# A change to a kernel

A Trainium2 kernel in raw Bass. Each change is traced through the code before it is run; then its result is given, and at the end why.

## The inputs

The reference program's inputs, by name, type and shape:

~~~text
x: float32 [2, 1024, 256]
ctx_768: float32 [2, 77, 192]
L0_xattn_Wq: float32 [256, 1024]
L0_xattn_Wk: float32 [192, 1024]
L0_xattn_Wv: float32 [192, 1024]
L0_xattn_Wo: float32 [1024, 256]
L0_xattn_bo: float32 [256]
L0_ffn_Ws1: float32 [256, 128]
L0_ffn_Ws2: float32 [128, 256]
L0_ffn_W1: float32 [8, 256, 128]
L0_ffn_W2: float32 [8, 128, 256]
L0_ffn_Wr: float32 [256, 8]
~~~

## The kernel

This version passes the check below. Parts that the changes do not touch are left out, as marked.

~~~python
from contextlib import ExitStack
import concourse.bass as bass
from concourse import mybir
from concourse.alu_op_type import AluOpType as ALU
F32 = mybir.dt.float32
F32R = mybir.dt.float32r
I32 = mybir.dt.int32
ACT = mybir.ActivationFunctionType
X = mybir.AxisListType.X
P = 128
# ... lines 11 to 24 stand in the diff
    KC = -(-HK // P)
# ... lines 26 to 38 stand in the diff
    HO = LO + P
    assert PB == 512 and HO + P == 1024
    with ExitStack() as ctx:
        def sb(name, shape, dt=F32):
            return ctx.enter_context(nc.sbuf_tensor(name, shape, dt))
        def psum(name, shape):
# ... lines 45 to 59 stand in the diff
        u_lo = sb("u_lo", [P, B, KC, D], F32R)
        bo_sb = sb("bo_sb", [P, D])
        wsr_sb = sb("wsr_sb", [P, DCH, NL])
        wsr_c = sb("wsr_c", [P, DCH, NL])
        ws2_sb = sb("ws2_sb", [P, D])
        ws2_hi = sb("ws2_hi", [P, D], F32R)
# ... lines 66 to 74 stand in the diff
        x_sb = sb("x_sb", [P, TILES, D])
        xt_sb = sb("xt_sb", [P, DCH, B, TQ])
# ... lines 77 to 84 stand in the diff
        probs = sb("probs", [P, 2, KC * P])
        pt_hi = sb("pt_hi", [P, KC * P + P], F32R)
        pt_lo = sb("pt_lo", [P, KC * P + P], F32R)
        g_sb = sb("g_sb", [P, D])
# ... lines 89 to 118 left out
        xn = x_sb[:, 0, :]
        xnt = x_sb[:, 1, :].rearrange("p (c n) -> p c n", c=DCH)
        hr = xt_flat[:, 0:E * P].rearrange("p (e n) -> p e n", e=E)
        s_ps = psum("s_ps", [P, 4, 512])
        g_ps = psum("g_ps", [P, 1024])
        o_ps = psum("o_ps", [P, 512])
        f_ps = psum("f_ps", [P, 512])
# ... lines 126 to 133 stand in the diff
        x_in = [sem(f"x_in{i}") for i in range(4)]
        y_out = sem("y_out")
        w12_in = sem("w12_in")
        const_ready = sem("const_ready")
        fill_ready = sem("fill_ready")
        wmean_ready = sem("wmean_ready")
        ws2hi_ready, ws2lo_ready = sem("ws2hi_ready"), sem("ws2lo_ready")
# ... lines 141 to 148 stand in the diff
        ahi_ready = sem("ahi_ready")
        alo_ready = sem("alo_ready")
        wsr_ready = sem("wsr_ready")
        u_ready = [sem(f"u_ready{b}") for b in range(B)]
        uhi_ready = [sem(f"uhi_ready{b}") for b in range(B)]
        ulo_ready = [sem(f"ulo_ready{b}") for b in range(B)]
        ulast_ready = sem("ulast_ready")
        ulasthi_ready = sem("ulasthi_ready")
        ulastlo_ready = sem("ulastlo_ready")
        bn1_done, mv1_done, var1_done = sem("bn1_done"), sem("mv1_done"), sem("var1_done")
        rstd1_done = sem("rstd1_done")
# ... lines 160 to 162 left out
        exp_done = sem("exp_done")
# ... lines 164 to 192 left out
        def hidden_units(t):
            return o_ps[:, 0:P] if isinstance(t, int) and t == TILES - 1 else f_ps[:, D:D + FE]
        x_rows = x.rearrange("b (n p) d -> p n b d", p=P)
        out_rows = out.rearrange("b (n p) d -> p n b d", p=P)
        xt_rows = x_t.rearrange("(c p) (b n) -> p c b n", p=P, b=B)
        y_pairs = y_sb[:, :, :].rearrange("p (n b) d -> p n b d", b=B)
        x_pairs = x_sb[:, :, :].rearrange("p (n b) d -> p n b d", b=B)
        NB = TQ // P
        GB = NB // 4
        def pairs(eng, first, last, step):
            with eng.Fori(first // 2, last // 2) as j:
                for par in range(2):
                    step(2 * j + par, par)
# ... lines 206 to 221 stand in the diff
            def load_x_t(i):
                for c in range(DCH):
                    sp.dma_start(xt_sb[:, c, :, i * GB * P:(i + 1) * GB * P],
                                 xt_rows[:, c, :, i * GB * P:(i + 1) * GB * P]).then_inc(xt_in[i], 16)
            def load_x(i):
# ... lines 227 to 234 stand in the diff
            sp.dma_start(ws2_sb[:, :], ws2).then_inc(ws2_in, 16)
            for i in range(1, 4):
                load_x_t(i)
                load_x(i)
            def keep_x1(k):
                sp.wait_ge(x1_ready, 2 * k + 2)
                sp.dma_start(x1_sb[:, bass.ds(2 * k, 2), :], x1_tr[:, :, :]).then_inc(x1_kept, 16)
            def store(k):
                sp.wait_ge(y_ready, 2 * k + 2)
                sp.dma_start(out_rows[:, k, :, :], y_sb[:, bass.ds(2 * k, 2), :]).then_inc(y_out, 16)
            keep_x1(0)
            with sp.Fori(1, NB) as k:
                keep_x1(k)
                store(k - 1)
            for b in range(B):
                sp.wait_ge(y_ready, 2 * (NB - 1) + b + 1)
                sp.dma_start(out_rows[:, NB - 1, b, :], y_sb[:, 2 * (NB - 1) + b, :]).then_inc(y_out, 16)
            sp.wait_ge(y_out, 16 * (NB + 1))
            sp.wait_ge(gs, GATE_STEPS)
            any_open = sp.value_load(flag[0:1, 0:1], min_val=0, max_val=1)
            with sp.If(any_open > 0):
                sp.dma_start(w1_sb[:, :, :, :].rearrange("p e c f -> p (e c) f"),
                             w1.rearrange("e (c p) f -> p (e c) f", p=P)).then_inc(w12_in, 16)
                sp.dma_start(w2_sb[:, :, :], w2.rearrange("e p d -> p e d")).then_inc(w12_in, 16)
                with sp.Fori(0, NB) as k:
                    sp.wait_ge(r_acc, 2 * k + 2)
                    sp.dma_start(out_rows[:, k, :, :], y_sb[:, bass.ds(2 * k, 2), :]).then_inc(r_out, 16)
                sp.wait_ge(r_out, 16 * NB)
# ... lines 263 to 283 stand in the diff
                    mm.then_inc(a_ready, 1)
            def three(out_ap, hi, lo, rhs_hi, rhs_lo, first, last):
# ... lines 286 to 307 stand in the diff
                for half, c in parts:
                    if isinstance(t, int) and t == 0 and c == 0:
                        pe.wait_ge(alo_ready, (half + 1) * H // 2)
                    cols = slice(half * HALF, (half + 1) * HALF)
                    mm = three(s_ps[:, 2 * par + half, 0:HALF], xt_hi[:, par, c, :], xt_lo[:, par, c, :],
                               a_hi[:, c, par, cols], a_lo[:, c, par, cols], c == 0, c == DCH - 1)
                if parts[-1] == (1, 1):
                    mm.then_inc(s_ready, 1)
            def transposes(t, par):
                if live(t, TILES):
                    pe.wait_ge(probs_ready, 2 * t + 1)
                    for c in range(KC):
                        if (c + 1) * P > HALF and c * P <= HALF:
                            pe.wait_ge(probs_ready, 2 * t + 2)
                        to = pt_bank(t, par, c) if c < KC - 1 else g_ps[:, LO:LO + P]
                        mm = pe.transpose(to, probs[:, par, c * P:(c + 1) * P], ident[:, :])
                        if c == KC - 2 or (late(t) and c == 1):
                            mm.then_inc(pt_done, 1)
                if live(t - 2, TILES):
                    pe.wait_ge(h2_ready, t - 1)
                    mm = pe.transpose(g_ps[:, HO:HO + P], h2[:, par, :], ident[:, :])
                return mm
            def transposes_x1(t, par, mm):
                if live(t - 1, TILES):
                    pe.wait_ge(x1_ready, t)
                    for c in range(DCH):
                        mm = pe.transpose(g_ps[:, XO + c * P:XO + (c + 1) * P],
                                          x1_tr[:, 1 - par, c * P:(c + 1) * P], ident[:, :])
                mm.then_inc(g_done, 1)
            def ffn_rows(t):
                pe.wait_ge(ptlo_last, t + 1)
                return three(f_ps[:, 0:D], pt_hi[:, KC * P:], pt_lo[:, KC * P:], ws2_hi[:, :], ws2_lo[:, :], True, True)
            def ffn(t, par):
                pe.wait_ge(g_ready, t)
                if not isinstance(t, int) or t >= 2:
                    pe.wait_ge(logits_done, t - 1)
                if not isinstance(t, int) or t >= 3:
                    pe.wait_ge(y_ready, t - 2)
                for c in range(DCH):
                    mm = pe.matmul(f_ps[:, D:D + NL], g_sb[:, c * P:(c + 1) * P], wsr_c[:, c, :],
                                   start=c == 0, stop=c == DCH - 1)
                if live(t - 2, TILES):
                    mm = ffn_rows(t)
# ... lines 351 to 360 stand in the diff
                        pe.wait_ge(ptlo_ready, pt_count(t, 1))
                    if c == KC - 1:
                        pe.wait_ge(ptlo_last, t + 1)
                    k = slice(0, P if c < KC - 1 else KLAST)
                    mm = three(o_ps[:, 0:D], pt_hi[k, c * P:(c + 1) * P], pt_lo[k, c * P:(c + 1) * P],
                               u_hi[k, par, c, :], u_lo[k, par, c, :], c == 0, c == KC - 1)
                mm.then_inc(o_ready, 1)
            def step(t, par):
                mm = transposes(t, par)
                if live(t + 2, TILES) and live(t - 1, TILES):
                    scores(t + 2, par, ((0, 0),))
                    transposes_x1(t, par, mm)
                    scores(t + 2, par, ((0, 1), (1, 0), (1, 1)))
                else:
                    transposes_x1(t, par, mm)
                    if live(t + 2, TILES):
                        scores(t + 2, par)
                if live(t - 1, TILES):
                    ffn(t, par)
                attention(t, par)
            pe.wait_ge(fill_ready, 1)
            for _ in range(WARM_UP):
# ... lines 383 to 410 stand in the diff
            pairs(pe, 2, TILES - 2, step)
            def turned_hidden(to, x1_t):
                for c in range(DCH):
                    mm = pe.matmul(to, wsr_c[:, c, 0:FE], x1_t[:, c * P:(c + 1) * P], start=c == 0, stop=c == DCH - 1)
                mm.then_inc(f_ready, 1)
            def late_logits(t, x1_t):
                for c in range(DCH):
                    mm = pe.matmul(s_ps[:, 2 * (t % 2) + 1, 0:E], x1_t[:, c * P:(c + 1) * P], wsr_c[:, c, FE:NL],
                                   start=c == 0, stop=c == DCH - 1)
                mm.then_inc(last_logits, 1)
            def late_rows(t):
                pe.wait_ge(h2_ready, t + 1)
                pe.matmul(s_ps[:, 2 * (t % 2), 0:D], h2[:, t % 2, :], ws2_sb[:, :], start=True, stop=True).then_inc(last_ready, 1)
# ... lines 424 to 441 left out
            pe.matmul(o_ps[0:1, 0:1], gate_any[:, 0:1], mean_of[:, 0:1], start=True, stop=True).then_inc(gs, 1)
            pe.wait_ge(gs, GATE_STEPS)
            any_open = pe.value_load(flag[0:1, 0:1], min_val=0, max_val=1)
            with pe.If(any_open > 0):
                pe.wait_ge(w12_in, 32)
                with pe.Fori(0, TILES) as t:
                    pe.wait_ge(r_x, t + 1)
                    for c in range(DCH):
                        mm = pe.transpose(g_ps[:, c * P:(c + 1) * P], xn[:, c * P:(c + 1) * P], ident[:, :])
                    mm.then_inc(r_xt, 1)
                    pe.wait_ge(r_xtc, t + 1)
                    for e in range(E):
                        for c in range(DCH):
                            mm = pe.matmul(s_ps[:, e // 4, (e % 4) * P:(e % 4 + 1) * P], w1_sb[:, e, c, :], xnt[:, c, :],
                                           start=c == 0, stop=c == DCH - 1)
                    mm.then_inc(r_h, 1)
                    pe.wait_ge(r_hc, t + 1)
                    for e in range(E):
                        mm = pe.matmul(routed_banks[e // 2][:, (e % 2) * D:(e % 2 + 1) * D], hr[:, e, :], w2_sb[:, e, :],
                                       start=True, stop=True)
                    mm.then_inc(r_y, 1)
        @block.scalar
        def _(act):
            def copy_transposes(t, par):
                if late(t) and t < TILES:
                    for pair in range(2):
                        act.wait_ge(pt_done, pt_count(t, pair))
                        act.activation(pt_hi[:, 2 * pair * P:2 * (pair + 1) * P], (g_ps[:, 0:2 * P], s_ps[:, 2 * par, 0:2 * P])[pair],
                                       ACT.Copy).then_inc(pthi_ready, 1)
                elif live(t, TILES):
                    act.wait_ge(pt_done, t + 1)
                    act.activation(pt_hi[:, 0:PB], g_ps[:, 0:PB], ACT.Copy).then_inc(pthi_ready, 1)
                act.wait_ge(g_done, t + 1)
                if isinstance(t, int) and t == TILES:
                    act.activation(g_last[:, :], g_ps[:, XO:XO + D], ACT.Copy).then_inc(g_ready, 1)
                elif live(t - 1, TILES):
                    act.activation(g_sb[:, :], g_ps[:, XO:XO + D], ACT.Copy).then_inc(g_ready, 1)
                if live(t, TILES):
                    n = last_columns(t)
                    act.activation(pt_hi[:, PB:PB + n], g_ps[:, LO:LO + n], ACT.Copy).then_inc(pthi_last, 1)
            def exps(t, par, half):
# ... lines 483 to 489 left out
                e.then_inc(exp_done, 1)
# ... lines 491 to 493 left out
            def step(t, par):
                copy_transposes(t, par)
                if live(t + 1, TILES):
                    exps(t + 1, 1 - par, 1)
                if live(t - 1, TILES):
                    relu(t - 1, 1 - par)
                if live(t + 2, TILES):
                    exps(t + 2, par, 0)
            def hi_of_u(b, i, bank):
                act.wait_ge(u_ready[b], i + 1)
                act.activation(u_hi[:, b, 2 * i:2 * i + 2, :].rearrange("p c d -> p (c d)"), bank[:, :], ACT.Copy).then_inc(uhi_ready[b], 1)
            for g in range(H // 2):
# ... lines 506 to 539 stand in the diff
            for t in range(TILES - 2, TILES + 1):
                step(t, t % 2)
            act.wait_ge(gs, 3)
            act.activation(gap_e[:, :], gap_s[:, :], ACT.Exp).then_inc(gs, 1)
            act.wait_ge(gs, GATE_STEPS)
            any_open = act.value_load(flag[0:1, 0:1], min_val=0, max_val=1)
            with act.If(any_open > 0):
                with act.Fori(0, TILES) as t:
                    act.wait_ge(r_xt, t + 1)
                    act.activation(xnt, g_ps[:, 0:D].rearrange("p (c n) -> p c n", c=DCH), ACT.Copy).then_inc(r_xtc, 1)
# ... lines 550 to 554 left out
        def _(pool):
            def turned_x(t, par):
                if isinstance(t, int) and t % (2 * GB) == 0:
                    pool.wait_ge(xt_in[t // (2 * GB)], 32)
                if not isinstance(t, int) or t >= 2:
                    pool.wait_ge(s_ready, t - 1)
                src = xt_sb[:, :, par, bass.ds((t // 2) * P if isinstance(t, int) else block_col(t, par), P)]
                if isinstance(t, int) and t < 2:
                    pool.tensor_copy(xt_hi[:, par, :, :], src).then_inc(xthi_first, 1)
                    pool.wait_ge(xthi_first, t + 1)
                else:
                    pool.tensor_copy(xt_hi[:, par, :, :], src).then_inc(xthi_done, 1)
                    wait_apart(pool, xthi_done, t - 1)
                pool.tensor_tensor(xt_lo[:, par, :, :], src, xt_hi[:, par, :, :].bitcast(F32), ALU.subtract).then_inc(xt_ready, 1)
# ... lines 569 to 577 stand in the diff
                hs = slice(half * H // 2, (half + 1) * H // 2)
                pool.tensor_tensor(rows, rows, recip[:, par, hs].unsqueeze(2).broadcast_to([P, H // 2, TK]),
                                   ALU.mult).then_inc(probs_ready, 1)
            def step(t, par):
                normalise(t, par, 0)
                if isinstance(t, int) and t == 0:
                    normalise(t, par, 1)
                    turned_x(t + 2, par)
                else:
                    if live(t + 2, TILES):
                        turned_x(t + 2, par)
                    normalise(t, par, 1)
                pool.tensor_tensor(xb_sb[:, par, :], x_sb[:, t, :], bo_sb[:, :], ALU.add).then_inc(xb_ready, 1)
            pool.memset(ident[:, :], 0.0).then_inc(const_ready, 1)
            pool.memset(pow_neg[:, :], -0.5).then_inc(const_ready, 1)
            pool.memset(pow_pos[:, :], 0.5).then_inc(const_ready, 1)
            pool.wait_ge(const_ready, 3)
            pool.affine_select(out=ident[:, :], in_=ident[:, :], compare_op=ALU.not_equal, fill=1.0, base=0,
# ... lines 596 to 607 stand in the diff
            pool.wait_ge(bo_in, 16)
            pool.wait_ge(x_in[0], 32)
            step(0, 0)
            for i in range(1, 4):
# ... lines 612 to 622 stand in the diff
                pool.wait_ge(rvar2_done, done)
# ... lines 624 to 645 stand in the diff
            def aggregate_x1(t, par):
                wait_apart(dve, bn2_done, t + 1)
                dve.bn_aggr(mv2[:, par, :], bn2[:, par, :]).then_inc(mv2_done, 1)
            def variance_x1(t, par):
                dve.wait_ge(mv2_done, t + 1)
                dve.tensor_scalar(var2[:, par:par + 1], mv2[:, par, 1:2], EPS, None, ALU.add).then_inc(var2_done, 1)
            def rvar_x1(t, par):
                dve.wait_ge(var2_done, t + 1)
                dve.reciprocal(rvar2[:, bass.ds(t, 1)], var2[:, par:par + 1]).then_inc(rvar2_done, 1)
# ... lines 655 to 659 left out
            def neg_maxima(t, par):
                if isinstance(t, int) and t == 0:
                    dve.wait_ge(rstd1_done, 1)
# ... lines 663 to 665 left out
            def reciprocals(t, par, half):
                dve.wait_ge(exp_done, 2 * t + half + 1)
                hs = slice(half * H // 2, (half + 1) * H // 2)
                dve.reciprocal(recip[:, par, hs], sums[:, par, hs]).then_inc(recip_ready, 1)
            def lo_of_transposes(t, par):
                if late(t):
                    for pair in range(2):
                        at = slice(2 * pair * P, 2 * (pair + 1) * P)
                        dve.wait_ge(pthi_ready, pt_count(t, pair))
                        dve.tensor_tensor(pt_lo[:, at], (g_ps[:, 0:2 * P], s_ps[:, 2 * par, 0:2 * P])[pair], pt_hi[:, at].bitcast(F32),
                                          ALU.subtract).then_inc(ptlo_ready, 1)
                    return
                dve.wait_ge(pthi_ready, t + 1)
                dve.tensor_tensor(pt_lo[:, 0:PB], g_ps[:, 0:PB], pt_hi[:, 0:PB].bitcast(F32),
                                  ALU.subtract).then_inc(ptlo_ready, 1)
            def lo_of_last(t, par):
                dve.wait_ge(pthi_last, t + 1)
                n = last_columns(t)
                dve.tensor_tensor(pt_lo[:, PB:PB + n], g_ps[:, LO:LO + n], pt_hi[:, PB:PB + n].bitcast(F32),
                                  ALU.subtract).then_inc(ptlo_last, 1)
            def attended(t, par):
# ... lines 687 to 690 left out
                dve.tensor_tensor(x1_tr[:, par, :], o_ps[:, 0:D], xb_sb[:, par, :], ALU.add).then_inc(x1_ready, 1)
# ... lines 692 to 694 left out
            def top_logits(t, par):
                if late(t):
                    dve.wait_ge(last_logits, t - LAST + 1)
                    rows = s_ps[:, 2 * par + 1, 0:E]
                else:
                    wait_apart(dve, f_ready, t + 1)
                    rows = f_ps[:, D + FE:D + NL]
                dve.max(top8[:, par, :], rows).then_inc(top_done, 1)
                dve.tensor_copy(logits[:, t, :], rows).then_inc(logits_done, 1)
            def logit_gap(t, par):
                dve.wait_ge(top_done, t + 1)
                dve.tensor_scalar(gap[:, bass.ds(t, 1)], top8[:, par, 1:2], top8[:, par, 0:1], None, ALU.subtract).then_inc(gap_done, 1)
            def result(t, par):
                if late(t):
                    dve.wait_ge(last_ready, t - LAST + 1)
                    rows = s_ps[:, 2 * par, 0:D]
                    x1_rows = x1_tr[:, par, :]
                else:
                    dve.wait_ge(f_ready, t + 2)
                    rows = f_ps[:, 0:D]
                    dve.wait_ge(x1_kept, 8 * (t - par) + 16)
                    x1_rows = x1_sb[:, t, :]
# ... lines 717 to 734 stand in the diff
                    top_logits(t - 1, 1 - par)
                attended(t, par)
                if live(t - 1, TILES):
                    logit_gap(t - 1, 1 - par)
                if live(t - 2, TILES):
                    result(t - 2, par)
                reciprocals(t + 2, par, 0)
            def lo_of_u(b, i, bank):
                dve.wait_ge(uhi_ready[b], i + 1)
                at = (slice(None), b, slice(2 * i, 2 * i + 2), slice(None))
# ... lines 745 to 752 stand in the diff
                dve.wait_ge(wq_in[i], 16)
                dve.tensor_reduce(wq_mean[:, 0, hs], wqt_sb[:, hs, :], X, ALU.add).then_inc(wqs, 1)
                dve.wait_ge(wqs, 2 * i + 1)
                dve.tensor_scalar(wq_mean[:, 1, hs], wq_mean[:, 0, hs], 1.0 / D, None, ALU.mult).then_inc(wqs, 1)
# ... lines 757 to 769 stand in the diff
                dve.tensor_tensor(a_lo[at], a_banks[h][:, 0:DCH * BK].rearrange("p (c b k) -> p c b k", c=DCH, b=B),
                                  a_hi[at].bitcast(F32), ALU.subtract).then_inc(alo_ready, 1)
# ... lines 772 to 810 stand in the diff
                par = t % 2
                lo_of_transposes(t, par)
                if t > LAST:
# ... lines 814 to 841 left out
            dve.tensor_scalar(gap_d[:, :], gap_e[:, :], 1.0, None, ALU.add).then_inc(gs, 1)
# ... lines 843 to 847 left out
            dve.tensor_scalar(flag[:, :], o_ps[0:1, 0:1], 0.0, None, ALU.is_gt).then_inc(gs, 1)
            dve.wait_ge(gs, GATE_STEPS)
            any_open = dve.value_load(flag[0:1, 0:1], min_val=0, max_val=1)
            with dve.If(any_open > 0):
                dve.wait_ge(x1_kept, 16 * NB)
                with dve.Fori(0, TILES) as t:
                    dve.bn_stats(r_bn[:, :], x1_sb[:, t, :]).then_inc(r_dve, 1)
# ... lines 855 to 858 left out
                    dve.bn_aggr(r_mv[:, :], r_bn[:, :]).then_inc(r_dve, 1)
                    dve.wait_ge(r_dve, 11 * t + 4)
                    dve.tensor_scalar(xn, x1_sb[:, t, :], r_mv[:, 0:1], rstd2[:, bass.ds(t, 1)],
                                      ALU.subtract, ALU.mult).then_inc(r_x, 1)
# ... lines 863 to 865 left out
                    for e in range(E):
                        acc = dve.scalar_tensor_tensor(
                            out=y_sb[:, t, :], in0=routed_banks[e // 2][:, (e % 2) * D:(e % 2 + 1) * D],
                            scalar=gate_e[:, e:e + 1], in1=y_sb[:, t, :], op0=ALU.mult, op1=ALU.add)
# ... lines 870 to 873 left out
    return nc
def kernel(x, ctx_768, L0_xattn_Wq, L0_xattn_Wk, L0_xattn_Wv, L0_xattn_Wo, L0_xattn_bo,
           L0_ffn_Ws1, L0_ffn_Ws2, L0_ffn_W1, L0_ffn_W2, L0_ffn_Wr):
# ... lines 877 to 890 stand in the diff
    nc = bacc.Bacc("TRN2", target_bir_lowering=False, num_devices=1)
    ins = [nc.dram_tensor(name, a.shape, mybir.dt.from_np(a.dtype), kind="ExternalInput").ap() for name, a in arrays.items()]
    out = nc.dram_tensor("out", x.shape, mybir.dt.from_np(x.dtype), kind="ExternalOutput").ap()
    program(nc, *ins, out)
    result = run_bass_kernel_spmd(nc, [arrays], core_ids=[0])
    return result.results[0]["out"]
~~~

## The check

Each version is built for the chip and then run in the instruction-level simulator with its race detector on. The run must end, and the outputs must be finite and agree with the reference within bounds. A version can fail by a data race, a semaphore race, a deadlock, NaN or inf, wrong values, a read of memory that it has not written, or a refusal by the build. The simulator fills memory that was never written with NaN and refuses most reads of bytes that still belong to an earlier tile.

## Change 1, to the kernel above

~~~diff
--- before.py
+++ after.py
@@ -11,14 +11,14 @@
 EPS = 1e-5
 def live(t, tiles):
     return not isinstance(t, int) or 0 <= t < tiles
-def program(nc, x, x_t, ctx_t, wq_t, wk, wv, wo, bo, ws1, ws2, w1, w2, wr, out):
+def program(nc, x, x_t, ctx_p, wq_t, wk_p, wv_p, wo, bo, ws1, ws2, w1, w2, wr, out):
     B, TQ, D = x.shape
-    TK = ctx_t.shape[1] // B
-    DC = ctx_t.shape[0]
-    H = wk.shape[1] // P
+    TK = ctx_p.shape[2] // B
+    H = wo.shape[0] // P
+    HG = H // 2
+    WB = wk_p.shape[2] // P
     E, _, FE = w1.shape
     DCH = D // P
-    CP = DC // 2
     BK = B * TK
     HK = H * TK
     HALF = H // 2 * TK
@@ -26,13 +26,13 @@
     KLAST = HK - (KC - 1) * P
     TILES = B * TQ // P
     TG = TILES // 4
-    STATS = ((0, 2), (2, 2 * TG), (2 * TG, 3 * TG), (3 * TG, TILES))
     NL = FE + E
     SCALE2 = float(P) ** -0.5
     assert B == 2 and FE == P and TILES % 4 == 0 and HALF <= 512 and KC == 5 and DCH == 2
     GATE_STEPS = 9
-    WARM_UP = 7
-    WK_PARTS = ((0, H // 4), (H // 4, H // 2), (H // 2, H))
+    WARM_UP = 9
+    HALFP = P // 2
+    assert WB == HG + 2 and HG == 4
     PB = (KC - 1) * P
     XO = PB
     LO = XO + D
@@ -45,15 +45,13 @@
             return ctx.enter_context(nc.psum_tensor(name, shape, F32))
         def sem(name):
             return ctx.enter_context(nc.semaphore(name))
-        ctx_sb = sb("ctx_sb", [CP, 2, BK])
+        ctx_sb = sb("ctx_sb", [P, 2, BK])
         wqt_sb = sb("wqt_sb", [P, H, D])
         wq_mean = sb("wq_mean", [P, 2, H])
         wo_sb = sb("wo_sb", [P, H, D])
         kt_sb = sb("kt_sb", [P, H, BK])
-        vt_hi = sb("vt_hi", [P, B, H * (P + TK) + P], F32R)
-        vt_lo = sb("vt_lo", [P, B, H * (P + TK) + P], F32R)
-        wo_hi = sb("wo_hi", [P, H, D], F32R)
-        wo_lo = sb("wo_lo", [P, H, D], F32R)
+        vt_sb = sb("vt_sb", [P, H, BK])
+        ut_sb = sb("ut_sb", [P, DCH, B, HK])
         a_hi = sb("a_hi", [P, DCH, B, HK], F32R)
         a_lo = sb("a_lo", [P, DCH, B, HK], F32R)
         u_hi = sb("u_hi", [P, B, KC, D], F32R)
@@ -66,9 +64,9 @@
         ws2_lo = sb("ws2_lo", [P, D], F32R)
         ident = sb("ident", [P, P])
         mean_of = sb("mean_of", [P, P])
-        pow_neg = sb("pow_neg", [P, 2 * TG])
-        bn1 = sb("bn1", [P, TILES, 6])
-        mv1 = sb("mv1", [P, TILES, 2])
+        pow_neg = sb("pow_neg", [P, 2])
+        bn1 = sb("bn1", [P, 2, 6])
+        mv1 = sb("mv1", [P, 2, 2])
         var1 = sb("var1", [P, TILES])
         rstd1 = sb("rstd1", [P, TILES])
         pow_pos = sb("pow_pos", [P, TILES])
@@ -77,8 +75,8 @@
         xb_sb = sb("xb_sb", [P, 2, D])
         x1_sb = sb("x1_sb", [P, TILES, D])
         assert TILES == 2 * H and H * D == 2 * H * P
-        wk_sb = x1_sb[0:CP, 0:H, :].rearrange("p (c e) d -> p c (e d)", c=2)
-        wv_sb = x1_sb[0:CP, H:2 * H, :].rearrange("p (c e) d -> p c (e d)", c=2)
+        wk_sb = sb("wk_sb", [P, 2, WB, P])
+        wv_sb = sb("wv_sb", [P, 2, WB, P])
         y_sb = sb("y_sb", [P, TILES, D])
         xt_hi = sb("xt_hi", [P, 2, DCH, P], F32R)
         xt_lo = sb("xt_lo", [P, 2, DCH, P], F32R)
@@ -126,8 +124,9 @@
         routed_banks = [s_ps[:, 2, :], s_ps[:, 3, :], o_ps[:, :], f_ps[:, :]]
         a_banks = [s_ps[:, i, :] for i in range(4)] + [g_ps[:, 0:512], g_ps[:, 512:1024], o_ps[:, :], f_ps[:, :]]
         once_banks = [g_ps[:, 0:512], g_ps[:, 512:1024], o_ps[:, :], f_ps[:, :]]
-        ctx_in, wsr_in, wv_in, wo_in, bo_in = (sem(n) for n in ("ctx_in", "wsr_in", "wv_in", "wo_in", "bo_in"))
-        wk_in = {heads[0]: sem(f"wk_in{heads[0]}") for heads in WK_PARTS}
+        ctx_in, wsr_in, wo_in, bo_in = (sem(n) for n in ("ctx_in", "wsr_in", "wo_in", "bo_in"))
+        wk_in = [sem(f"wk_in{i}") for i in range(2)]
+        wv_in = [sem(f"wv_in{i}") for i in range(2)]
         ws2_in = sem("ws2_in")
         wq_in = [sem(f"wq_in{i}") for i in range(2)]
         xt_in = [sem(f"xt_in{i}") for i in range(4)]
@@ -141,8 +140,9 @@
         kt_ready = sem("kt_ready")
         kt_copied = sem("kt_copied")
         vt_ready = sem("vt_ready")
-        vthi_ready, vtlo_ready = sem("vthi_ready"), sem("vtlo_ready")
-        wohi_ready, wolo_ready = sem("wohi_ready"), sem("wolo_ready")
+        vt_copied = sem("vt_copied")
+        ut_ready = sem("ut_ready")
+        ut_copied = sem("ut_copied")
         wqs = sem("wqs")
         wq_ready = sem("wq_ready")
         a_ready = sem("a_ready")
@@ -206,16 +206,14 @@
         def wait_apart(eng, semaphore, count):
             eng.wait_ge(const_ready, 4)
             eng.wait_ge(semaphore, count)
-        def vt_heads(vt):
-            return vt[:, :, 0:H * (P + TK)].rearrange("p b (h n) -> p h b n", h=H)
         block = ctx.enter_context(nc.Block())
         @block.sync
         def _(sp):
-            sp.dma_start(ctx_sb[:, :, :], ctx_t.rearrange("(c p) n -> p c n", p=CP)).then_inc(ctx_in, 16)
-            for heads in WK_PARTS:
-                cols = slice(heads[0] * P, heads[1] * P)
-                sp.dma_start(wk_sb[:, :, cols], wk.rearrange("(c p) n -> p c n", p=CP)[:, :, cols]).then_inc(wk_in[heads[0]], 16)
-            sp.dma_start(wv_sb[:, :, :], wv.rearrange("(c p) n -> p c n", p=CP)).then_inc(wv_in, 16)
+            sp.dma_start(ctx_sb[:, :, :], ctx_p).then_inc(ctx_in, 16)
+            for i in range(2):
+                sp.dma_start(wk_sb[:, i, :, :].rearrange("p e c -> p (e c)"), wk_p[:, i, :]).then_inc(wk_in[i], 16)
+            for i in range(2):
+                sp.dma_start(wv_sb[:, i, :, :].rearrange("p e c -> p (e c)"), wv_p[:, i, :]).then_inc(wv_in[i], 16)
             for i in range(2):
                 sp.dma_start(wqt_sb[:, i * H // 2:(i + 1) * H // 2, :],
                              wq_t.rearrange("(h p) d -> p h d", p=P)[:, i * H // 2:(i + 1) * H // 2, :]).then_inc(wq_in[i], 16)
@@ -227,8 +225,8 @@
                 for b in range(B):
                     sp.dma_start(x_pairs[:, i * GB:(i + 1) * GB, b, :], x_rows[:, i * GB:(i + 1) * GB, b, :]).then_inc(x_in[i], 16)
             load_x_t(0)
+            load_x(0)
             sp.dma_start(wo_sb[:, :, :], wo.rearrange("(h p) d -> p h d", p=P)).then_inc(wo_in, 16)
-            load_x(0)
             sp.dma_start(wsr_sb[:, :, 0:FE], ws1.rearrange("(c p) f -> p c f", p=P)).then_inc(wsr_in, 16)
             sp.dma_start(wsr_sb[:, :, FE:NL], wr.rearrange("(c p) e -> p c e", p=P)).then_inc(wsr_in, 16)
             sp.dma_start(bo_sb[:, :], bo.rearrange("(a d) -> a d", a=1).broadcast_to([P, D])).then_inc(bo_in, 16)
@@ -263,21 +261,27 @@
         @block.tensor
         def _(pe):
             def context_rows(w, w_in, banks, ready):
-                for g in range(H // 2):
-                    if 2 * g in w_in:
-                        pe.wait_ge(w_in[2 * g], 16)
-                    for h in (2 * g, 2 * g + 1):
-                        for c in range(2):
-                            mm = pe.matmul(banks[g][:, (h % 2) * BK:(h % 2 + 1) * BK], w[:, c, h * P:(h + 1) * P],
-                                           ctx_sb[:, c, :], start=c == 0, stop=c == 1)
-                    mm.then_inc(ready, 1)
+                for i in range(2):
+                    pe.wait_ge(w_in[i], 16)
+                    for j in range(HG):
+                        h = HG * i + j
+                        pe.matmul(banks[h // 2][:, (h % 2) * BK:(h % 2 + 1) * BK], w[:, i, j, :], ctx_sb[:, 0, :],
+                                  start=h % 2 == 0, stop=False)
+                    for j in range(2):
+                        for half in range(2):
+                            h = HG * i + 2 * half + j
+                            rows = slice(half * HALFP, (half + 1) * HALFP)
+                            mm = pe.matmul(banks[h // 2][:, j * BK:(j + 1) * BK], w[rows, i, HG + j, :],
+                                           ctx_sb[rows, 1, :], start=False, stop=j == 1)
+                            if j == 1:
+                                mm.then_inc(ready, 1)
             def make_a():
                 for h in range(H):
                     pe.wait_ge(wq_ready, h // (H // 2) + 1)
                     if h < 4:
                         pe.wait_ge(kt_copied, h + 1)
                     else:
-                        pe.wait_ge(vtlo_ready, h - 3)
+                        pe.wait_ge(vt_copied, h - 3)
                     for c in range(DCH):
                         mm = pe.matmul(a_banks[h][:, c * BK:(c + 1) * BK], wqt_sb[:, h, c * P:(c + 1) * P],
                                        kt_sb[:, h, :], start=True, stop=True)
@@ -286,22 +290,30 @@
                 pe.matmul(out_ap, hi, rhs_hi, start=first, stop=False)
                 pe.matmul(out_ap, lo, rhs_hi, start=False, stop=False)
                 return pe.matmul(out_ap, hi, rhs_lo, start=False, stop=last)
+            def make_ut():
+                for h in range(H):
+                    if h == 0:
+                        pe.wait_ge(wo_in, 16)
+                        pe.wait_ge(vt_copied, H // 2)
+                    pe.wait_ge(alo_ready, H // 2 + h + 1) if h < H // 2 else pe.wait_ge(ut_copied, h - H // 2 + 1)
+                    for c in range(DCH):
+                        mm = pe.matmul(once_banks[h % 4][:, c * BK:(c + 1) * BK], wo_sb[:, h, c * P:(c + 1) * P],
+                                       vt_sb[:, h, :], start=True, stop=True)
+                    mm.then_inc(ut_ready, 1)
             def u_chunk(b, c, to):
                 rows = P if c < KC - 1 else KLAST
-                heads = [h for h in range(H) if h * TK < c * P + rows and (h + 1) * TK > c * P]
-                for h in heads:
-                    if b == 0:
-                        pe.wait_ge(wolo_ready, h // 2 + 1)
-                    at = slice((c + h + 1) * P, (c + h + 1) * P + rows)
-                    mm = three(to[0:rows, :], vt_hi[:, b, at], vt_lo[:, b, at], wo_hi[:, h, :], wo_lo[:, h, :],
-                               h == heads[0], h == heads[-1])
+                for d in range(DCH):
+                    mm = pe.transpose(to[0:rows, d * P:(d + 1) * P], ut_sb[:, d, b, c * P:c * P + rows], ident[:, :])
                 return mm
             def make_u(b, i, bank):
+                pe.wait_ge(ut_copied, H // 2 + 2 * i + b + 1)
                 for c in (2 * i, 2 * i + 1):
                     mm = u_chunk(b, c, bank[:, (c % 2) * D:(c % 2 + 1) * D])
                 mm.then_inc(u_ready[b], 1)
             def scores(t, par, parts=((0, 0), (0, 1), (1, 0), (1, 1))):
                 if parts[0] == (0, 0):
+                    if isinstance(t, int) and t == 2:
+                        pe.wait_ge(ulastlo_ready, 1)
                     pe.wait_ge(xt_ready, t + 1)
                     if not isinstance(t, int) or t >= 2:
                         pe.wait_ge(exp_done, 2 * t - 2)
@@ -351,10 +363,9 @@
                 mm.then_inc(f_ready, 1)
             def attention(t, par):
                 if isinstance(t, int) and t < 2:
-                    pe.wait_ge(ulo_ready[t], 2)
-                    if t == 0:
-                        pe.wait_ge(ulo_ready[1], 2)
-                        pe.wait_ge(ulastlo_ready, 1)
+                    for b in range(B):
+                        pe.wait_ge(ulo_ready[b], 2)
+                    pe.wait_ge(ulastlo_ready, 1)
                 pe.wait_ge(ptlo_ready, pt_count(t, 0))
                 for c in range(KC):
                     if c == 2 and late(t):
@@ -383,28 +394,28 @@
                 pe.matmul(f_ps[:, 0:P], mean_of[:, :], mean_of[:, :], start=True, stop=True)
             pe.wait_ge(ctx_in, 16)
             context_rows(wk_sb, wk_in, [s_ps[:, g, :] for g in range(4)], kt_ready)
-            context_rows(wv_sb, {0: wv_in}, once_banks, vt_ready)
+            context_rows(wv_sb, wv_in, once_banks, vt_ready)
             make_a()
             scores(0, 0, ((0, 0), (0, 1)))
             pe.wait_ge(wsr_in, 32)
-            pe.wait_ge(fill_ready, 4)
             for c in range(DCH):
                 mm = pe.matmul(s_ps[:, 2, 0:NL], mean_of[:, :], wsr_sb[:, c, :], start=c == 0, stop=c == DCH - 1)
             mm.then_inc(wmean_ready, 1)
             scores(0, 0, ((1, 0), (1, 1)))
             pe.wait_ge(wsr_ready, 1)
             scores(1, 1)
-            make_u(0, 0, g_ps[:, 0:512])
-            make_u(0, 1, g_ps[:, 512:1024])
+            make_ut()
+            pe.wait_ge(const_ready, 4)
+            for i in range(2):
+                for b in range(B):
+                    make_u(b, i, once_banks[2 * i + b])
+            pe.wait_ge(ut_copied, H)
+            pe.wait_ge(exp_done, 1)
             for b in range(B):
-                mm = u_chunk(b, KC - 1, f_ps[:, b * D:(b + 1) * D])
+                mm = u_chunk(b, KC - 1, s_ps[:, 0, b * D:(b + 1) * D])
             mm.then_inc(ulast_ready, 1)
-            pe.wait_ge(ulo_ready[0], 1)
-            make_u(1, 0, g_ps[:, 0:512])
-            make_u(1, 1, o_ps)
-            pe.wait_ge(const_ready, 4)
-            pe.wait_ge(ulo_ready[0], 2)
-            pe.wait_ge(ulo_ready[1], 1)
+            for b in range(B):
+                pe.wait_ge(ulo_ready[b], 1)
             step(0, 0)
             step(1, 1)
             pe.wait_ge(ws2lo_ready, 1)
@@ -506,34 +517,26 @@
                 act.wait_ge(kt_ready, g + 1)
                 act.activation(kt_sb[:, 2 * g:2 * g + 2, :].rearrange("p h n -> p (h n)"), s_ps[:, g, 0:2 * BK],
                                ACT.Copy, scale=SCALE2).then_inc(kt_copied, 1)
-            act.wait_ge(fill_ready, 3)
             for g in range(H // 2):
                 act.wait_ge(vt_ready, g + 1)
-                for h in (2 * g, 2 * g + 1):
-                    v = act.activation(vt_heads(vt_hi)[:, h, :, P:P + TK],
-                                       once_banks[g][:, (h % 2) * BK:(h % 2 + 1) * BK].rearrange("p (b n) -> p b n", b=B), ACT.Copy)
-                v.then_inc(vthi_ready, 1)
+                act.activation(vt_sb[:, 2 * g:2 * g + 2, :].rearrange("p h n -> p (h n)"), once_banks[g][:, 0:2 * BK],
+                               ACT.Copy).then_inc(vt_copied, 1)
             for h in range(H):
                 act.wait_ge(a_ready, h + 1)
                 act.activation(a_hi[:, :, :, h * TK:(h + 1) * TK],
                                a_banks[h][:, 0:DCH * BK].rearrange("p (c b k) -> p c b k", c=DCH, b=B),
                                ACT.Copy).then_inc(ahi_ready, 1)
-                for q in {H // 2 - 1: (0,), H // 2: (1,), H - 1: (2, 3)}.get(h, ()):
-                    hs = slice(2 * q, 2 * q + 2)
-                    act.wait_ge(wo_in, 16)
-                    act.activation(wo_hi[:, hs, :], wo_sb[:, hs, :], ACT.Copy).then_inc(wohi_ready, 1)
             act.wait_ge(ws2_in, 16)
             act.activation(ws2_hi[:, :], ws2_sb[:, :], ACT.Copy).then_inc(ws2hi_ready, 1)
             exps(0, 0, 0)
             exps(0, 0, 1)
-            hi_of_u(0, 0, g_ps[:, 0:512])
-            hi_of_u(0, 1, g_ps[:, 512:1024])
             exps(1, 1, 0)
+            for i in range(2):
+                for b in range(B):
+                    hi_of_u(b, i, once_banks[2 * i + b])
             act.wait_ge(ulast_ready, 1)
-            act.activation(u_hi[0:KLAST, :, KC - 1, :], f_ps[0:KLAST, :].rearrange("p (b d) -> p b d", b=B),
+            act.activation(u_hi[0:KLAST, :, KC - 1, :], s_ps[0:KLAST, 0, :].rearrange("p (b d) -> p b d", b=B),
                            ACT.Copy).then_inc(ulasthi_ready, 1)
-            hi_of_u(1, 0, g_ps[:, 0:512])
-            hi_of_u(1, 1, o_ps)
             step(0, 0)
             step(1, 1)
             pairs(act, 2, TILES - 2, step)
@@ -569,9 +572,9 @@
             def block_col(t, par):
                 return (t - par) * (P // 2)
             def rstd_x(i):
-                pool.wait_ge(var1_done, i + 1)
-                at = slice(*STATS[i])
-                pool.tensor_tensor(rstd1[:, at], var1[:, at], pow_neg[:, 0:at.stop - at.start], ALU.pow).then_inc(rstd1_done, 1)
+                pool.wait_ge(var1_done, 2 * i + 2)
+                at = bass.ds(2 * i, 2)
+                pool.tensor_tensor(rstd1[:, at], var1[:, at], pow_neg[:, :], ALU.pow).then_inc(rstd1_done, 1)
             def normalise(t, par, half):
                 pool.wait_ge(recip_ready, 2 * t + half + 1)
                 rows = probs[:, par, half * HALF:(half + 1) * HALF].rearrange("p (h k) -> p h k", k=TK)
@@ -596,12 +599,7 @@
                                pattern=[[-1, P]], channel_multiplier=1).then_inc(const_ready, 1)
             turned_x(0, 0)
             turned_x(1, 1)
-            for q in range(H // 2):
-                hs = slice(2 * q, 2 * q + 2)
-                pool.wait_ge(wohi_ready, q + 1)
-                pool.tensor_tensor(wo_lo[:, hs, :], wo_sb[:, hs, :], wo_hi[:, hs, :].bitcast(F32), ALU.subtract).then_inc(wolo_ready, 1)
-                if q == 2:
-                    rstd_x(0)
+            rstd_x(0)
             pool.wait_ge(ws2hi_ready, 1)
             pool.tensor_tensor(ws2_lo[:, :], ws2_sb[:, :], ws2_hi[:, :].bitcast(F32), ALU.subtract).then_inc(ws2lo_ready, 1)
             rstd_x(1)
@@ -612,11 +610,10 @@
                 pool.wait_ge(xt_in[i], 32)
                 pool.wait_ge(x_in[i], 32)
             step(1, 1)
-            pairs(pool, 2, TG, step)
-            rstd_x(2)
-            pairs(pool, TG, TG + 2, step)
-            rstd_x(3)
-            pairs(pool, TG + 2, TILES - 2, step)
+            with pool.Fori(1, TILES // 2 - 1) as j:
+                step(2 * j, 0)
+                rstd_x(j + 1)
+                step(2 * j + 1, 1)
             for t in range(TILES - 2, TILES):
                 step(t, t % 2)
             for tiles, done in ((slice(0, LAST), LAST), (slice(LAST, TILES), TILES)):
@@ -624,22 +621,13 @@
                 pool.tensor_tensor(rstd2[:, tiles], rvar2[:, tiles], pow_pos[:, tiles], ALU.pow).then_inc(gs, 1)
         @block.vector
         def _(dve):
-            def stats_of(t):
-                dve.bn_stats(bn1[:, t, :], x_sb[:, t, :]).then_inc(bn1_done, 1)
-            def aggregate_x(t):
-                dve.wait_ge(bn1_done, t + 1)
-                dve.bn_aggr(mv1[:, t, :], bn1[:, t, :]).then_inc(mv1_done, 1)
-            def stats_x(i):
-                for t in range(*STATS[i]):
-                    if t % TG == 0:
-                        dve.wait_ge(x_in[t // TG], 32)
-                    stats_of(t)
-            def variance_x(i):
-                first, last = STATS[i]
-                for t in range(last - 1 if i == 3 else first, last):
-                    aggregate_x(t)
-                dve.wait_ge(mv1_done, last)
-                dve.tensor_scalar(var1[:, first:last], mv1[:, first:last, 1], EPS, None, ALU.add).then_inc(var1_done, 1)
+            def stats_x(t, par):
+                dve.bn_stats(bn1[:, par, :], x_sb[:, t, :]).then_inc(bn1_done, 1)
+            def aggregate_x(t, par):
+                dve.bn_aggr(mv1[:, par, :], bn1[:, par, :]).then_inc(mv1_done, 1)
+            def variance_x(t, par):
+                dve.wait_ge(mv1_done, t + 1)
+                dve.tensor_scalar(var1[:, bass.ds(t, 1)], mv1[:, par, 1:2], EPS, None, ALU.add).then_inc(var1_done, 1)
             def stats_x1(t, par):
                 dve.wait_ge(x1_ready, t + 1)
                 dve.bn_stats(bn2[:, par, :], x1_tr[:, par, :]).then_inc(bn2_done, 1)
@@ -717,18 +705,26 @@
                 dve.wait_ge(rvar2_done, t + 1)
                 dve.scalar_tensor_tensor(out=y_sb[:, t, :], in0=rows, scalar=rvar2[:, bass.ds(t, 1)],
                                          in1=x1_rows, op0=ALU.mult, op1=ALU.add).then_inc(y_ready, 1)
-            def step(t, par):
+            def step(t, par, ahead=None):
                 lo_of_transposes(t, par)
                 if live(t - 1, TILES):
                     stats_x1(t - 1, 1 - par)
+                if ahead:
+                    stats_x(t + ahead, par)
                 lo_of_last(t, par)
                 if live(t - 1, TILES):
                     aggregate_x1(t - 1, 1 - par)
+                if ahead:
+                    dve.wait_ge(bn1_done, t + ahead + 1)
                 maxima(t + 2, par)
+                if ahead:
+                    aggregate_x(t + ahead, par)
                 reciprocals(t + 1, 1 - par, 1)
                 if live(t - 1, TILES):
                     variance_x1(t - 1, 1 - par)
                 neg_maxima(t + 2, par)
+                if ahead:
+                    variance_x(t + ahead, par)
                 if live(t - 1, TILES):
                     rvar_x1(t - 1, 1 - par)
                     squares(t - 1, 1 - par)
@@ -745,8 +741,6 @@
                 dve.tensor_tensor(u_lo[at], bank[:, :].rearrange("p (c d) -> p c d", c=2), u_hi[at].bitcast(F32),
                                   ALU.subtract).then_inc(ulo_ready[b], 1)
             dve.memset(mean_of[:, :], 1.0 / D).then_inc(fill_ready, 1)
-            dve.memset(vt_hi[:, :, :].bitcast(F32), 0.0).then_inc(fill_ready, 1)
-            dve.memset(vt_lo[:, :, :].bitcast(F32), 0.0).then_inc(fill_ready, 1)
             dve.memset(probs[:, :, HK:KC * P], 0.0).then_inc(fill_ready, 1)
             for i in range(2):
                 hs = slice(i * H // 2, (i + 1) * H // 2)
@@ -757,13 +751,6 @@
                 dve.wait_ge(wqs, 2 * i + 2)
                 dve.tensor_tensor(wqt_sb[:, hs, :], wqt_sb[:, hs, :],
                                   wq_mean[:, 1, hs].unsqueeze(2).broadcast_to([P, H // 2, D]), ALU.subtract).then_inc(wq_ready, 1)
-            for g in range(H // 2):
-                dve.wait_ge(vthi_ready, g + 1)
-                for h in (2 * g, 2 * g + 1):
-                    v = dve.tensor_tensor(vt_heads(vt_lo)[:, h, :, P:P + TK],
-                                          once_banks[g][:, (h % 2) * BK:(h % 2 + 1) * BK].rearrange("p (b n) -> p b n", b=B),
-                                          vt_heads(vt_hi)[:, h, :, P:P + TK].bitcast(F32), ALU.subtract)
-                v.then_inc(vtlo_ready, 1)
             for h in range(H):
                 dve.wait_ge(ahi_ready, h + 1)
                 at = (slice(None), slice(None), slice(None), slice(h * TK, (h + 1) * TK))
@@ -772,39 +759,51 @@
             dve.wait_ge(wmean_ready, 1)
             dve.tensor_tensor(wsr_c[:, :, :], wsr_sb[:, :, :],
                               s_ps[:, 2, 0:NL].unsqueeze(1).broadcast_to([P, DCH, NL]), ALU.subtract).then_inc(wsr_ready, 1)
-            stats_x(0)
-            variance_x(0)
+            dve.wait_ge(x_in[0], 32)
+            for t in range(2):
+                stats_x(t, t)
+            for t in range(2):
+                dve.wait_ge(bn1_done, t + 1)
+                aggregate_x(t, t)
+            for t in range(2):
+                variance_x(t, t)
             maxima(0, 0)
             neg_maxima(0, 0)
             maxima(1, 1)
             neg_maxima(1, 1)
-            stats_x(1)
-            variance_x(1)
-            reciprocals(0, 0, 0)
-            reciprocals(0, 0, 1)
-            lo_of_u(0, 0, g_ps[:, 0:512])
-            lo_of_u(0, 1, g_ps[:, 512:1024])
-            stats_x(2)
-            variance_x(2)
+            for h in range(H):
+                dve.wait_ge(ut_ready, h + 1)
+                dve.tensor_copy(ut_sb[:, :, :, h * TK:(h + 1) * TK],
+                                once_banks[h % 4][:, 0:DCH * BK].rearrange("p (c b k) -> p c b k", c=DCH, b=B)).then_inc(ut_copied, 1)
+                if h == 4:
+                    reciprocals(0, 0, 0)
+                if h == 6:
+                    reciprocals(0, 0, 1)
             reciprocals(1, 1, 0)
-            lo_of_u(1, 0, g_ps[:, 0:512])
+            for t in range(2, TG):
+                stats_x(t, t % 2)
+            for t in range(2, TG):
+                dve.wait_ge(bn1_done, t + 1)
+                aggregate_x(t, t % 2)
+            for t in range(2, TG):
+                variance_x(t, t % 2)
+            for i in range(2):
+                for b in range(B):
+                    lo_of_u(b, i, once_banks[2 * i + b])
             dve.wait_ge(ulasthi_ready, 1)
-            dve.tensor_tensor(u_lo[0:KLAST, :, KC - 1, :], f_ps[0:KLAST, :].rearrange("p (b d) -> p b d", b=B),
+            dve.tensor_tensor(u_lo[0:KLAST, :, KC - 1, :], s_ps[0:KLAST, 0, :].rearrange("p (b d) -> p b d", b=B),
                               u_hi[0:KLAST, :, KC - 1, :].bitcast(F32), ALU.subtract).then_inc(ulastlo_ready, 1)
-            lo_of_u(1, 1, o_ps)
             dve.wait_ge(rstd1_done, 2)
-            for t in range(TG):
-                step(t, t % 2)
-                if t == 0:
-                    dve.wait_ge(x_in[3], 32)
-                stats_of(3 * TG + t)
-                if t > 0:
-                    aggregate_x(3 * TG + t - 1)
-            variance_x(3)
-            dve.wait_ge(rstd1_done, 3)
-            pairs(dve, TG, 2 * TG, step)
-            dve.wait_ge(rstd1_done, 4)
-            pairs(dve, 2 * TG, TILES - 4, step)
+            dve.wait_ge(x_in[1], 32)
+            for t in range(2):
+                step(t, t, TG)
+            dve.wait_ge(x_in[2], 32)
+            dve.wait_ge(x_in[3], 32)
+            with dve.Fori(1, (TILES - TG) // 2) as j:
+                dve.wait_ge(rstd1_done, j + 2)
+                for par in range(2):
+                    step(2 * j + par, par, TG)
+            dve.wait_ge(rstd1_done, TILES // 2)
             for t in range(TILES - 4, LAST):
                 step(t, t % 2)
             for t in (LAST, LAST + 1):
@@ -877,14 +876,20 @@
     import numpy as np
     from concourse import bacc
     from concourse.bass_utils import run_bass_kernel_spmd
+    def context_rows(c):
+        return np.stack([c[:P], np.concatenate([c[P:], c[P:]])], axis=1)
+    def weight_rows(w):
+        halves = w.reshape(w.shape[0], 2, -1, P)
+        tail = halves[P:].reshape(P // 2, 2, 2, 2, P).transpose(2, 0, 1, 3, 4).reshape(P, 2, 2, P)
+        return np.concatenate([halves[:P], tail], axis=2).reshape(P, 2, -1)
     x = np.asarray(x)
     context = np.asarray(ctx_768)
     arrays = {
         "x": x,
         "x_t": x.reshape(-1, x.shape[-1]).T,
-        "ctx_t": context.reshape(-1, context.shape[-1]).T,
+        "ctx_p": context_rows(context.reshape(-1, context.shape[-1]).T),
         "wq_t": np.asarray(L0_xattn_Wq).T,
-        "wk": L0_xattn_Wk, "wv": L0_xattn_Wv, "wo": L0_xattn_Wo, "bo": L0_xattn_bo,
+        "wk_p": weight_rows(np.asarray(L0_xattn_Wk)), "wv_p": weight_rows(np.asarray(L0_xattn_Wv)), "wo": L0_xattn_Wo, "bo": L0_xattn_bo,
         "ws1": L0_ffn_Ws1, "ws2": L0_ffn_Ws2, "w1": L0_ffn_W1, "w2": L0_ffn_W2, "wr": L0_ffn_Wr,
     }
     arrays = {f"in_{name}": np.ascontiguousarray(a) for name, a in arrays.items()}
~~~

### Trace

1. Hunks in order.
 - Header: `TK`, `H`, `HG`, `WB` come from the new shapes. `STATS`, `WK_PARTS` and `CP` go, and `WARM_UP` becomes 9.
 - Buffers: `vt_hi/lo` and `wo_hi/lo` go. `vt_sb`, `ut_sb` and separate `wk_sb`/`wv_sb` come in. `bn1`/`mv1` shrink to two slots and `pow_neg` to 2 columns.
 - Semaphores: `wk_in[2]`, `wv_in[2]`, `vt_copied`, `ut_ready`, `ut_copied`.
 - SP: new loads, and `load_x(0)` moves before wo.
 - PE: `context_rows`, `make_ut`, `u_chunk`, `make_u`, a wait in `scores`, waits in `attention`, and the prologue.
 - ACT: `vt_sb` copies and the order of `hi_of_u`. The last chunk sits in `s_ps` bank 0.
 - Pool: `rstd_x` per pair. DVE: statistics four tiles ahead, `ut` copies, removed memsets.
 - Host: `context_rows`, `weight_rows`.

2. Shapes. `TILES == 2 * H` with H=8 gives 16 tiles, TG=4, NB=8, GB=2. KC=5 and HALF≤512 put TK in 65..80. TK=77 serves as the example: BK=154, HK=616, KLAST=104. `reshape(P // 2, 2, 2, 2, P)` needs 64 tail rows, so the context depth must be 192, consistent with the old CP=96. The depth itself is printed with the inputs: 192.

3. Host packing. `halves` is (192,2,4,128). The tail goes (p,i,half,j,c) to (half,p,i,j,c), which puts head 4i+2·half+j at rows 64·half and slot 4+j. The PE reads `w[rows, i, HG + j, :]` with `h = HG * i + 2 * half + j`, which matches. The context tail is duplicated in both halves, so `ctx_sb[rows, 1, :]` is right for both, and both operands start at partition 0 or both at 64.

4. PSUM flags in `context_rows`. For i=0, h=0 starts bank 0 and clears its bits; h=1 has `start=False` on columns 154..307. Does it add to stale data? The Trainium skill's PSUM page says a `first_mm` clears the bits of the whole 2 KiB bank and a later matmul without it overwrites where the bit is clear. Columns 154..307 are therefore overwritten, and the tail matmuls add. No second start falls in the bank. The stop sits only on j=1, and the skill says `last_mm` has no observable effect.

5. Do different row tiles meet in one bank? Half 0 always goes to bank 2i and half 1 to bank 2i+1. The order is (bank 0, bank 1, bank 0 inc, bank 1 inc), so the two 64-row tiles use separate banks. The increments arrive in bank order 0,1,2,3, matching `kt_ready, g + 1` and `vt_ready, g + 1`.

6. `make_a`, h=4..7, reuses `once_banks[0..3]` behind `vt_copied, h - 3`. Only ACT reads those banks now, so the dropped `vtlo_ready` has no remaining reader to protect.

7. `make_ut`. Trips h=0..3 wait for `alo_ready` 5..8, the last reads of `once_banks[0..3]`. Trips h=4..7 wait for `ut_copied` 1..4. The first trip also waits for wo and for all four `vt_copied`. The output per c is (d, b k), and DVE's rearrange "p (c b k)" writes `ut_sb[:, c, b, h*TK:...]`, consistent.

8. `make_u`: waits are 5,6,7,8 for banks 0,1,2,3. Bank 0 was last read by ut copy h=4 (count 5) and bank 3 by h=7 (count 8). As to data, chunks 0,1 reach column 255 (heads 0..3); chunks 2,3 reach 511, which is head 6, count 7. The last chunk waits for 8. `ident` is guarded by `const_ready, 4`. All sources are written.

9. Last chunk in `s_ps` bank 0. Scores of tile 0 half 0 were there. `exp_done, 1` follows ACT's read, and that exp follows DVE's maxima through the negated maxima (its own wait is in the omitted lines). The next writer is `scores(2, ...)`, which waits for `ulastlo_ready, 1`. Partitions 0..103 and both D-column halves are written before ACT reads `s_ps[0:KLAST, 0, :]`.

10. Entry to step 0. Transposes write both g_ps banks; `ulo_ready[0]`≥1 and `ulo_ready[1]`≥1 free exactly `once_banks[0]` and `[1]`. o_ps is held until both reach 2 in `attention(0)`, and f_ps is first written by `ffn` at step 1, after that.

11. Removed waits. `pe.wait_ge(fill_ready, 4)` used to cover the probs tail memset too. Can the PE transpose read columns HK..639 early? The memset precedes every `alo_ready` increment on DVE, whose queue the skill calls strict FIFO. The PE waits for `alo_ready` 8, far later. The `alo_ready` increments sit on later DVE compute instructions, so the wait for them covers the memset; DVE's waits on `wqs` and `ahi_ready` also lie between. ACT's `fill_ready, 3` guarded only the deleted `vt_hi`. The x1_sb alias is gone, so keeping x1 has no weight reader to outrun.

12. Two-slot statistics. `stats_x(2)` rewrites bn1 slot 0 after `variance_x` waited for `mv1_done` 1 and 2. `aggregate_x(2)` rewrites mv1 slot 0 after `neg_maxima(0,0)` waited for `rstd1_done` 1, which needs `var1_done` 2. Step 0's `aggregate_x(4)` follows `rstd1_done, 2`. In the loop, j=1 waits for 3 (var 6), before tiles 6,7. Slots are never overwritten early.

13. Counts. Tile t+2 needs pair t/2+1, count t/2+2. At j=1, t=2,3 need 3; j=5 needs 7; the tail needs 8. Waits are `j + 2` and `TILES // 2`, exact. The bn1 wait at t=11 is 16, and statistics end at tile 15. x_in[1] covers tiles 4..7; x_in[2] and [3] are waited for before the loop.

14. Deadlock between Pool and DVE? DVE j=1 needs `rstd_x(2)`, behind Pool `step(2,0)`. That needs `recip_ready` 6, given in DVE step 1, and `s_ready` 3, from PE step 0. `rstd_x(2)` needs `var1_done` 6, also DVE step 1. At j=5, `step(10,0)` needs reciprocals of tile 10, from DVE step 9. Pool j=6 `rstd_x(7)` needs 16, from DVE step 11. No cycle.

15. Start-up. Pool's `rstd_x(1)` waits for var 4, behind the ut copies. Those need PE after `scores(1,1)` and ACT's `exp_done` 1 and 2, which need only `rstd_x(0)`. DVE's third reciprocal needs `exp_done` 3, and ACT now issues `exps(1,1,0)` before any `hi_of_u`. The chain runs on.

16. Space. Removed: 28,288 + 16,384 bytes per partition. Added: 4,928 + 9,856 + 12,288. The total falls.

17. Weighing. No fault followed to an end. The riskiest new access is the bank with one `start` for two heads, closed by `start=h % 2 == 0` under whole-bank clearing. Second is `s_ps` bank 0 for the last chunk, closed by `pe.wait_ge(ulastlo_ready, 1)`. The residual risk lies in omitted lines. The forecast is that the version passes.

Verdict before the run: it passes the check (chance of passing: 84 in 100).

### Result

The version passed the check. It also gave the right result on a Trainium2 chip.

## Why change 1 passed

A near version failed with a data race:

~~~text
PsumBankConflict: PSUM bank conflict (core 0): PE WRITE(g_ps) and the earlier DVE READ(g_ps) both use PSUM bank 4, partitions 0-31, and nothing orders them: the earlier instruction is DVE instruction #32 and engine PE is only synchronized with DVE instructions through #31.
Prior Instruction I-1127 : DVE TensorCopy wait:S[ut_ready]>=5 out=[dt.float32@ut_sb_set+308:[[2464, 128], [616, 4], [1, 77]]] in=[dt.float32@g_ps_set:[[1024, 128], [1, 308]]]  update:S[ut_copied]++1
[cut]
~~~

From that version to this one:

~~~diff
--- before.py
+++ after.py
@@ -307,5 +307,5 @@
                 return mm
             def make_u(b, i, bank):
-                pe.wait_ge(ut_copied, -(-(2 * i + 2) * P // TK))
+                pe.wait_ge(ut_copied, H // 2 + 2 * i + b + 1)
                 for c in (2 * i, 2 * i + 1):
                     mm = u_chunk(b, c, bank[:, (c % 2) * D:(c % 2 + 1) * D])
~~~

Each of the four `once_banks` is written twice in `make_ut`, for h and h+4, and then again by `make_u`. `make_u` must therefore wait for two things: the `ut_sb` columns it transposes, and DVE's last read of the bank it overwrites.

The near version counted only the first. With TK=77, `-(-(2 * i + 2) * P // TK)` gives 4 for i=0 and 7 for i=1, which covers the columns up to 255 and 511. Bank `once_banks[0]`, however, still held head 4, whose copy makes `ut_copied` 5. The message names that pair: a PE write to `g_ps` bank 4 against DVE instruction #32, the copy waiting for `ut_ready` 5, with PE synchronized only through #31.

The passing line, `pe.wait_ge(ut_copied, H // 2 + 2 * i + b + 1)`, gives 5, 6, 7 and 8 for banks 0 to 3. Those are exactly the copies of heads 4 to 7, and they cover the data as well. By the code the old counts 4, 4, 7 and 7 were short for banks 0, 1 and 3; only the first is reported.

The deciding rule comes from the message, and the Trainium skill's page on PSUM agrees: two engines on one bank and quadrant need an order.

The trace in hindsight. The forecast was right. Step 8 decided it: "waits are 5,6,7,8 for banks 0,1,2,3", with the bank's last read (5 for bank 0, 8 for bank 3) kept apart from the data need (count 7 for column 511). The near run confirms that the first of these matters on its own. Step 9 rests on left-out lines for the order of maxima before the exp, and step 2 took TK=77 as an example, which the message's 616 and 77 confirm. The pass settles, for the check, the doubts on `s_ps` bank 0, the two-slot statistics and the Pool and DVE waits; the correct chip result is consistent with the whole-bank clearing used in step 4.

To carry over. When a matmul chain cycles through a few PSUM banks and a later stage reuses them, compute the wait count twice, once for the data read and once for the last reader of the bank overwritten, and check that the wait meets the larger.
